# Transformer block: three softmax attention stages, gated experts, batch of eight

A Trainium2 kernel in raw Bass, and a series of changes to it. Each change is traced through the code, then its result is given.

`nc.Fori(0, B)` runs one batch element per trip, after a block that loads the weights and opens the first element. In each attention stage PE writes scores to the two `SCO` banks, DVE reduces them to `negmax`, and PE and DVE turn that into `mrow`, which SP copies into four rows of `qm` or one row of `qc`. PE then forms the transposed scores with that shift in the two `TRA` banks, ACT writes their exponentials to the two halves of `probs`, and PE multiplies them with the values into bank `OUT`. Expert products run beside stage 0 through banks `UP` and `DN`, with ACT, DVE and Pool making `h32`, `h_hi` and `h_lo`. Counting semaphores such as `score0`, `max0`, `trans0`, `exp0` and `pv0` order the engines, and `restart()` clears them with a barrier after each trip.

## The inputs

The reference program's inputs, by name, type and shape:

~~~text
L0_attn_x: float32 [8, 512, 128]
L0_attn_W_q: float32 [128, 128]
L0_attn_W_dkv: float32 [128, 32]
L0_attn_W_uk: float32 [32, 128]
L0_attn_W_uv: float32 [32, 128]
L0_attn_W_o: float32 [128, 128]
L0_attn_ln_gamma: float32 [32]
L0_attn_ln_beta: float32 [32]
L0_ffn_Wg: float32 [128, 8]
L0_ffn_bg: float32 [8]
L0_ffn_W1: float32 [8, 128, 512]
L0_ffn_b1: float32 [8, 512]
L0_ffn_W2: float32 [8, 512, 128]
L0_ffn_b2: float32 [8, 128]
L1_attn_cons_vec: float32 [16]
L1_attn_Wq: float32 [128, 128]
L1_attn_bq: float32 [128]
L1_attn_Wk: float32 [128, 128]
L1_attn_bk: float32 [128]
L1_attn_Wv: float32 [128, 128]
L1_attn_bv: float32 [128]
L1_attn_cg_W: float32 [128, 16]
L1_attn_cg_b: float32 [16]
L1_attn_am_W: float32 [16, 16]
L1_attn_am_b: float32 [16]
L1_attn_ca_Win: float32 [128, 384]
L1_attn_ca_bin: float32 [384]
L1_attn_ca_Wout: float32 [128, 128]
L1_attn_ca_bout: float32 [128]
L1_attn_mc_Win: float32 [128, 384]
L1_attn_mc_bin: float32 [384]
L1_attn_mc_Wout: float32 [128, 128]
L1_attn_mc_bout: float32 [128]
L1_attn_Wo: float32 [128, 128]
L1_attn_bo: float32 [128]
L1_ffn_w1_w: float32 [512, 128]
L1_ffn_w1_s: float32 [512]
L1_ffn_w2_w: float32 [512, 128]
L1_ffn_w2_s: float32 [512]
L1_ffn_h1_w: float32 [512, 512]
L1_ffn_h1_s: float32 [512]
L1_ffn_h2_w: float32 [512, 512]
L1_ffn_h2_s: float32 [512]
L1_ffn_w3_w: float32 [128, 512]
L1_ffn_w3_s: float32 [128]
~~~

## The kernel

This version passes the check below. Parts that the changes do not touch are left out, as marked.

~~~python
from contextlib import ExitStack
import numpy as np
import concourse.bass as bass
from concourse import mybir
P = 128
F32 = mybir.dt.float32
F16 = mybir.dt.float16
BF16 = mybir.dt.bfloat16
ACT = mybir.ActivationFunctionType
ALU = mybir.AluOpType
AX = mybir.AxisListType
B, T, D = 8, 512, 128
NC = T // P
NH, HD = 16, 8
NG, GH = 4, 4
MH, MD = 4, 32
E, HC = 8, 4
LAT = 32
EPS = 1e-5
CAUSAL_W = 0.7
META_W = (0.9 - 0.8) / 0.2 * 0.3
WIDE = [("l0_q", 128), ("l0_qr", 128), ("l0_o", 128), ("l1_q", 128), ("l1_k", 128), ("l1_v", 128),
        ("cg", 128), ("l1_o", 128), ("ca_q", 128), ("ca_k", 128), ("ca_v", 128), ("ca_o", 128),
        ("mc_q", 128), ("mc_k", 128), ("mc_v", 128), ("mc_o", 128), ("dkv", LAT), ("gate", E)]
COLS = [("bq", 1), ("bk", 1), ("ca_bq", 1), ("ca_bk", 1), ("mc_bq", 1), ("mc_bk", 1),
        ("ca_bo", 1), ("mc_bo", 1), ("cg_b", 1), ("am_b", 1), ("gamma", 1), ("beta", 1),
        ("b1", E * HC), ("s1", HC), ("s2", HC), ("hs1", HC), ("hs2", HC)]
ROWS = [("bv", 128), ("ca_bv", 128), ("mc_bv", 128), ("bo", 128), ("s3", 128), ("bg", E)]
CONST = [("ident", 128), ("mask", 128), ("maskT", 128), ("tri", E * E), ("cos", T), ("sin", T)]
SPLIT = [("W1", E * 512), ("W2", E * 512), ("F1", 512), ("F2", 512), ("G1", 2048), ("G2", 2048),
         ("F3", 512)]
def places(parts):
    at, out = 0, {}
    for name, n in parts:
        out[name] = (at, at + n)
        at += n
    return out, at
def constants():
    ident = np.eye(P, dtype=np.float32)
    q, k = np.arange(P)[:, None], np.arange(P)[None, :]
    mask = np.where(k > q, np.float32(-1e30), np.float32(0))
    e = np.arange(E)
    tri = np.broadcast_to((e[None, :] < e[:, None]).astype(np.float32).reshape(1, E * E), (P, E * E))
    half = HD // 2
    freq = (np.float32(1.0) / np.float32(10000.0) ** (np.arange(half, dtype=np.float32) / np.float32(half))).astype(np.float32)
    angle = (np.arange(T, dtype=np.float32)[:, None] * freq[None, :]).astype(np.float32)
    cos, sin = np.cos(angle).T, np.sin(angle).T
    cos_rows = np.tile(np.concatenate([cos, cos]), (NH, 1))
    sin_rows = np.tile(np.concatenate([-sin, sin]), (NH, 1))
    return np.ascontiguousarray(np.concatenate([ident, mask, mask.T, tri, cos_rows, sin_rows], axis=1), dtype=np.float32)
def build(nc, x_in, wide_in, lat_in, cols_in, rows_in, const_in, split_in, am_in, cons_in, b2_in, out):
    WIDE_AT, n_wide = places(WIDE)
    COLS_AT, n_cols = places(COLS)
    ROWS_AT, n_rows = places(ROWS)
    CONST_AT, n_const = places(CONST)
    SPLIT_AT, n_split = places(SPLIT)
    ctx = ExitStack()
    with ctx:
        def sb(name, shape, dt=F32):
            return ctx.enter_context(nc.sbuf_tensor(name, shape, dt))
        wide = sb("wide", [P, n_wide])
        latw = sb("latw", [LAT, 3 * 128])
        cols = sb("cols", [P, n_cols])
        rows = sb("rows", [P, n_rows])
        const = sb("const", [P, n_const])
        w_hi = sb("w_hi", [P, n_split], F16)
        w_lo = sb("w_lo", [P, n_split], F16)
        b2 = sb("b2", [E, 128])
        am = sb("am", [16, 128])
        cons = sb("cons", [16, 1])
        ident16 = sb("ident16", [P, P], F16)
        identb = sb("identb", [P, P], BF16)
        maskb = sb("maskb", [P, P], BF16)
        maskTb = sb("maskTb", [P, P], BF16)
        ones = sb("ones", [P, 32])
        neghalf = sb("neghalf", [P, NC])
        mod_bias = sb("mod_bias", [P, 1])
        half_s1 = sb("half_s1", [P, HC])
        s12 = sb("s12", [P, HC])
        ca_bo7 = sb("ca_bo7", [P, 1])
        mc_bo15 = sb("mc_bo15", [P, 1])
        def W(name):
            a, b = WIDE_AT[name]
            return wide[:, a:b]
        def V(name, i=0, n=P):
            a, _ = COLS_AT[name]
            return cols[0:n, a + i:a + i + 1]
        def R(name):
            a, b = ROWS_AT[name]
            return rows[:, a:b]
        def C(name):
            a, b = CONST_AT[name]
            return const[:, a:b]
        def part(w, name, i, n):
            a, _ = SPLIT_AT[name]
            return w[:, a + i * n:a + (i + 1) * n]
# ... lines 97 to 140 left out
        relay = nc.dram_tensor("relay", (2, 4, P, T), F16, kind="Internal").ap()
        psum = ctx.enter_context(nc.psum_tensor("banks", [P, 8, 512], F32))
        SCO, TRA, OUT, MIS, UP, DN = 0, 2, 4, 5, 6, 7
        TAIL = {48: [(1, 0)], 49: [(1, 1)], 50: [(1, 2), (0, 0)], 51: [(1, 3), (0, 1)], 52: [(0, 2)], 53: [(0, 3)]}
        PRO, POST = 0, 4
        NSPREAD, NMIX = 12 + 6, 6
        PRO1, SPAN = 4, {1: 10}
        LAG = 12
        NS = {0: 32, 1: 40, 2: 8}
        SCALE = {True: float(HD) ** -0.5, False: float(MD) ** -0.5}
        U = 8
        sems = {}
        def sem(name):
            if name not in sems:
                sems[name] = ctx.enter_context(nc.semaphore(name))
            return sems[name]
        stage = probs[:, :, :, :].rearrange("p a g t -> p a (g t)")
        s_stage = [ctx.enter_context(nc.semaphore(f"s_stage{n}")) for n in range(2)]
        s_in, s_split, s_free, s_set, s_am, s_one, s_zero, s_rows, s_half = (
            ctx.enter_context(nc.semaphore(n)) for n in ("s_in", "s_split", "s_free", "s_set", "s_am", "s_one", "s_zero", "s_rows", "s_half"))
        LOADS = [(at, min(GH * T, n_split - at)) for at in range(0, n_split, GH * T)]
        FIRST = 2 * HC
        REST = E * HC - FIRST
        def mm(bank, cols_, lhsT, rhs, start, stop, rows_=slice(0, P)):
            return nc.tensor.matmul(psum[rows_, bank, cols_], lhsT, rhs, start=start, stop=stop)
        def three(bank, cols_, parts):
# ... lines 167 to 173 left out
        def transpose_x(pe, L):
            pe.wait_ge(sem(f"xn{L}"), 1)
            for c in range(NC):
                last = nc.tensor.transpose(psum[:, MIS, c * P:(c + 1) * P], xn[:, c, :], C("ident"))
            last.then_inc(sem(f"xT_ps{L}"), 1)
            pe.wait_ge(sem(f"xT{L}"), 1)
        def project(bank, w, rhs, name):
            mm(bank, slice(0, T), w, rhs, True, True).then_inc(sem(name), 1)
        def values(bank, lhs, w, name, k=P):
            for c in range(NC):
                last = mm(bank, slice(c * P, (c + 1) * P), lhs[0:k, c * P:(c + 1) * P], w, True, True)
            last.then_inc(sem(name), 1)
        def chain_of(dve):
            count = [0]
            def link(ins):
                count[0] += 1
                ins.then_inc(sem("dve_chain"), 1)
                dve.wait_ge(sem("dve_chain"), count[0])
            return link
        def norm_stats(dve, link, src, n, tag):
# ... lines 194 to 199 left out
            link(ins)
            v.tensor_scalar(ve[:, :], mv[:, :, 1], EPS, None, ALU.add).then_inc(sem(f"ve{tag}"), 1)
            dve.wait_ge(sem(f"rstd{tag}"), 1)
        def normalise(dve, link, src, L):
            norm_stats(dve, link, lambda c: src[:, c, :], D, f"x{L}")
            for c in range(NC):
                ins = nc.vector.tensor_scalar(xn[:, c, :], src[:, c, :], mv[:, c, 0:1], rstd[:, c:c + 1],
                                              ALU.subtract, ALU.mult)
            ins.then_inc(sem(f"xn{L}"), 1)
        def split_x(dve, L):
            dve.wait_ge(sem(f"xh{L}"), 1)
            nc.vector.tensor_tensor(out=xl[:, :], in0=xT[:, :], in1=xh[:, :], op=ALU.subtract) \
                .then_inc(sem(f"xsplit{L}"), 1)
        def halves(link, src, w, at, name):
            link(nc.vector.tensor_copy(parts[:, w, at, :], src[:, :]))
            nc.vector.tensor_tensor(out=parts[:, w, at + 1, :], in0=src[:, :], in1=parts[:, w, at, :], op=ALU.subtract) \
                .then_inc(sem(name), 1)
# ... lines 217 to 225 left out
        def open_pe_lat(pe):
            pe.wait_ge(sem("latn"), 1)
            for c in range(NC):
                last = nc.tensor.transpose(psum[0:LAT, MIS, c * P:(c + 1) * P], latn[:, c, :], C("ident"))
            last.then_inc(sem("latT_ps"), 1)
        def open_pe_kv(pe):
            pe.wait_ge(sem("latT"), 1)
            pe.wait_ge(sem("rope_q"), 1)
            project(3, latw[:, 0:128], latT[:, :], "k_ps0")
            project(4, latw[:, 128:256], latT[:, :], "k_ps0")
            values(MIS, latT, latw[:, 256:384], "v_ps0", k=LAT)
        def open_dve_x(dve, link):
            dve.wait_ge(sem("x_in"), 16)
            normalise(dve, link, x_next, 0)
        def rope(dve, link, dst, ps, name):
# ... lines 241 to 243 left out
            link(v.tensor_tensor(out=t_b[:, :], in0=psum[:, 4, :], in1=C("sin"), op=ALU.mult))
            v.tensor_tensor(out=dst[:, :], in0=t_a[:, :], in1=t_b[:, :], op=ALU.add).then_inc(sem(name), 1)
            dve.wait_ge(sem(name), 1)
        def open_dve_lat(dve, link):
# ... lines 248 to 259 left out
        def open_dve_k(dve, link):
            rope(dve, link, k32, "k_ps0", "rope_k")
            halves(link, k32, 0, 2, "ksplit0")
# ... lines 263 to 278 left out
        def open_dve_gates(dve, link):
# ... lines 280 to 284 left out
            link(v.tensor_tensor(out=gates[:, :, :], in0=gates[:, :, :],
                                 in1=gsum[:, :].unsqueeze(2).broadcast_to([P, NC, E]), op=ALU.mult))
        def move(act, dst, bank, name, rows_=P, wait=None):
            act.wait_ge(sem(wait), 1)
            nc.scalar.activation(dst, psum[0:rows_, bank, :], ACT.Copy).then_inc(sem(name), 1)
        def take_x(act, L):
            move(act, xT[:, :], MIS, f"xT{L}", wait=f"xT_ps{L}")
            nc.scalar.activation(xh[:, :], psum[:, MIS, :], ACT.Copy).then_inc(sem(f"xh{L}"), 1)
        def open_act_lat(act):
            act.wait_ge(sem("latT_ps"), 1)
            nc.scalar.activation(latT[:, :], psum[0:LAT, MIS, :], ACT.Identity, scale=V("gamma", n=LAT),
                                 bias=V("beta", n=LAT)).then_inc(sem("latT"), 1)
# ... lines 297 to 302 left out
        def open_act_gates(act):
            act.wait_ge(sem("lg"), 1)
            nc.scalar.activation(gex[:, :, :], lg[:, :, :], ACT.Exp).then_inc(sem("gex"), 1)
        def first_up(pe, n, done):
            if n:
                pe.wait_ge(sem("relu"), done + n)
            three(UP, slice(0, T), [(part(w_hi, "W1", n, P), part(w_lo, "W1", n, P), xh[:, :], xl[:, :])]) \
                .then_inc(sem("up0"), 1)
        def first_relu(act, n, done):
            act.wait_ge(sem("up0"), done + n + 1)
            if n >= HC:
                act.wait_ge(sem("h_lo0"), done + n - HC + 1)
            nc.scalar.activation(h32[:, n % HC, :], psum[:, UP, :], ACT.Relu, bias=V("b1", n)).then_inc(sem("relu"), 1)
        def first_hi(dve, n, done):
            dve.wait_ge(sem("relu"), done + n + 1)
            nc.vector.tensor_copy(h_hi[:, n // HC, n % HC, :], h32[:, n % HC, :]).then_inc(sem("h_hi0"), 1)
        def first_lo(pool, n, done):
            pool.wait_ge(sem("h_hi0"), done + n + 1)
            nc.gpsimd.tensor_tensor(out=h_lo[:, n // HC, n % HC, :], in0=h32[:, n % HC, :], in1=h_hi[:, n // HC, n % HC, :],
                                    op=ALU.subtract).then_inc(sem("h_lo0"), 1)
        def inverse_root(pool, tag):
            pool.wait_ge(sem(f"ve{tag}"), 1)
            nc.gpsimd.tensor_tensor(out=rstd[:, :], in0=ve[:, :], in1=neghalf[:, :], op=ALU.pow) \
                .then_inc(sem(f"rstd{tag}"), 1)
        def load_x(sp, at):
            sp.dma_start(x_next[:, :, :], x_in[at].rearrange("b (c p) d -> p (b c) d", p=P)).then_inc(sem("x_in"), 16)
        def relayed(sp, w, first):
            sp.dma_start(relay[w, first:first + 2].rearrange("a p t -> p a t"), parts[:, w, first:first + 2, :]) \
                .then_inc(sem("relay1" if w else f"relay0_{first}"), 16)
        def spread_main(sp, L, n):
            sp.wait_ge(sem(f"qsplit{L}"), 1)
# ... lines 334 to 342 left out
            for g in range(GH):
                for j, a in enumerate((2, 3, 2)):
                    src = relay[0, a].rearrange("(m g d) t -> g d m t", g=GH, d=HD)[g]
                    sp.dma_start(kp[32 * g + j:32 * g + 32:4, g:NH:GH, :], src).then_inc(sem(f"spread{L}"), 16)
        def restart():
            numbers = sorted(s.num for s in sems.values())
            assert numbers == list(range(numbers[0], numbers[0] + len(numbers)))
            nc.sync.sem_clear(range(numbers[0], numbers[-1] + 1))
            nc.all_engine_barrier()
        with nc.Block() as block:
            @block.sync
            def _(sp):
                load_x(sp, slice(0, 1))
                for dst, src in ((const, const_in), (wide, wide_in), (cols, cols_in), (latw, lat_in),
                                 (b2, b2_in), (am, am_in), (cons, cons_in)):
                    sp.dma_start(dst[:, :], src).then_inc(s_in, 16)
                sp.dma_start(rows[:, :], rows_in.broadcast_to([P, n_rows])).then_inc(s_in, 16)
                for n, (a, w) in enumerate(LOADS):
                    if n >= 2:
                        sp.wait_ge(s_free, n - 1)
                    sp.dma_start(stage[:, n % 2, 0:w], split_in[:, a:a + w]).then_inc(s_stage[n % 2], 16)
                    if n == 0:
                        sp.wait_ge(s_one, 1)
                        sp.wait_ge(s_zero, 3)
                        for g in range(GH):
                            r = 32 * g + 3
                            sp.dma_start(kp[r:r + 1, g:NH:GH, :], kc[0:1, :, :]).then_inc(s_rows, 16)
                sp.wait_ge(s_rows, 16 * GH)
                sp.wait_ge(sem("spread0"), 16 * NSPREAD)
            @block.scalar
            def _(act):
                take_x(act, 0)
                act.wait_ge(s_in, 8 * 16)
                open_act_lat(act)
                act.wait_ge(s_zero, 4)
                open_act_v(act)
                for n, (a, w) in enumerate(LOADS):
                    if n == 2:
                        open_act_gates(act)
                    act.wait_ge(s_stage[n % 2], 16 * (n // 2 + 1))
                    nc.scalar.activation(w_hi[:, a:a + w], stage[:, n % 2, 0:w], ACT.Copy).then_inc(s_split, 1)
                    if n == 3:
                        spread_main(act, 0, 0)
                    if n:
                        first_relu(act, n - 1, 0)
                for n in range(len(LOADS) - 1, FIRST):
                    first_relu(act, n, 0)
            @block.vector
            def _(dve):
                nc.vector.memset(ones[:, :], 1.0)
                nc.vector.memset(neghalf[:, :], -0.5).then_inc(s_half, 1)
                nc.vector.memset(qs, 0.0)
                nc.vector.memset(kc, 1.0).then_inc(s_one, 1)
                dve.wait_ge(s_in, 8 * 16)
                nc.vector.tensor_copy(ident16[:, :], C("ident"))
                nc.vector.tensor_copy(identb[:, :], C("ident"))
                nc.vector.tensor_copy(maskb[:, :], C("mask"))
                nc.vector.tensor_copy(maskTb[:, :], C("maskT"))
                nc.vector.tensor_scalar(ca_bo7[:, :], V("ca_bo"), CAUSAL_W, None, ALU.mult)
                nc.vector.tensor_scalar(half_s1[:, :], cols[:, COLS_AT["s1"][0]:COLS_AT["s1"][1]], 0.5, None, ALU.mult)
                nc.vector.scalar_tensor_tensor(out=s12[:, :], in0=cols[:, COLS_AT["s1"][0]:COLS_AT["s1"][1]], scalar=0.5,
                                               in1=cols[:, COLS_AT["s2"][0]:COLS_AT["s2"][1]], op0=ALU.mult, op1=ALU.mult)
                nc.vector.tensor_scalar(mc_bo15[:, :], V("mc_bo"), META_W, None, ALU.mult)
                nc.vector.tensor_tensor(out=t_a[:, 0:1], in0=V("cg_b"), in1=V("am_b"), op=ALU.add).then_inc(s_set, 1)
                dve.wait_ge(s_set, 1)
                dve.wait_ge(s_am, 1)
                nc.vector.tensor_tensor(out=t_b[:, 0:1], in0=psum[:, 0, 0:1], in1=t_a[:, 0:1], op=ALU.add).then_inc(s_set, 1)
                dve.wait_ge(s_set, 2)
                nc.vector.tensor_scalar(mod_bias[:, :], t_b[:, 0:1], 0.5, None, ALU.mult).then_inc(s_set, 1)
                dve.wait_ge(s_set, 3)
                link = chain_of(dve)
                open_dve_x(dve, link)
                open_dve_lat(dve, link)
                open_dve_k(dve, link)
                for n, (a, w) in enumerate(LOADS):
                    if n == 2:
                        open_dve_rank(dve, link)
                        open_dve_gates(dve, link)
                    dve.wait_ge(s_split, n + 1)
                    nc.vector.tensor_tensor(out=w_lo[:, a:a + w], in0=stage[:, n % 2, 0:w], in1=w_hi[:, a:a + w],
                                            op=ALU.subtract).then_inc(s_free, 1)
                    if n:
                        first_hi(dve, n - 1, 0)
                for n in range(len(LOADS) - 1, FIRST):
                    first_hi(dve, n, 0)
            @block.tensor
            def _(pe):
                pe.wait_ge(s_in, 8 * 16)
                nc.tensor.matmul(psum[:, 0, 0:1], am[:, :], cons[:, :], start=True, stop=True).then_inc(s_am, 1)
                open_pe_x(pe)
                open_pe_lat(pe)
                open_pe_kv(pe)
                pe.wait_ge(s_free, 1)
                pe.wait_ge(sem("xsplit0"), 1)
                for n in range(FIRST):
                    first_up(pe, n, 0)
            @block.gpsimd
            def _(pool):
                nc.gpsimd.memset(vp[:, :, :, :], 0.0).then_inc(s_zero, 1)
                nc.gpsimd.memset(qm, 0.0).then_inc(s_zero, 1)
                nc.gpsimd.memset(kp[:, :, :], 0.0).then_inc(s_zero, 1)
                pool.wait_ge(s_zero, 3)
                nc.gpsimd.memset(vp[:, :, :, HD:HD + 1], 1.0).then_inc(s_zero, 1)
                pool.wait_ge(s_half, 1)
                inverse_root(pool, "x0")
                inverse_root(pool, "lat")
                for n in range(FIRST):
                    first_lo(pool, n, 0)
        restart()
        def main(st, gr):
            return st < 2 and gr < NG
        def width(st, c):
            return (P * (c + 1), P * c) if st == 0 else (T, 0)
        with nc.Fori(0, B) as i:
            with nc.Block() as block:
                @block.tensor
                def _(pe):
                    def score_unit(st, u):
                        gr, c, pair = u // U, (u % U) // 2, u % 2
                        if st == 1 and u == U * NG:
                            pe.wait_ge(sem("spread3"), 16 * NMIX)
                        kw, _ = width(st, c)
                        for s in range(2):
                            g = 2 * pair + s
                            if u:
                                pe.wait_ge(sem(f"max{st}"), 2 * u + s - 1)
                            if main(st, gr):
                                lhsT, rhs = qs[:, gr, c * P:(c + 1) * P], kp[:, GH * gr + g, 0:kw]
                            else:
                                lhsT, rhs = qc[0:96, g, c * P:(c + 1) * P], kc[0:96, g, 0:kw]
                            last = mm(SCO + s, slice(0, kw), lhsT, rhs, True, st != 0)
                            if st == 0:
                                last = mm(SCO + s, slice(kw - P, kw), identb[:, :], maskb[:, :], False, True)
                            last.then_inc(sem(f"score{st}"), 1)
                    def max_rows(st, gr):
                        pe.wait_ge(sem(f"max{st}"), 2 * U * (gr + 1))
                        if gr:
                            pe.wait_ge(sem(f"mrow{st}"), gr)
                        elif st == 2:
                            pe.wait_ge(sem("vp0"), 1)
                        for c in range(NC):
                            last = mm(MIS, slice(c * P, (c + 1) * P), negmax[:, gr, c, :], ident16[:, :], True, True,
                                      rows_=slice(0, GH))
                        last.then_inc(sem(f"mrow_ps{st}"), 1)
                    def trans_unit(st, u):
                        gr, c, pair = u // U, (u % U) // 2, u % 2
                        if st == 2 and u == 0:
                            for name in ("vc2", "rope_k"):
                                pe.wait_ge(sem(name), 1)
                        if u % U == 0:
                            pe.wait_ge(sem(f"qm{st}_{gr}"), 16 * (1 if main(st, gr) else MH))
                        _, q0 = width(st, c)
                        for s in range(2):
                            g = 2 * pair + s
                            if u:
                                pe.wait_ge(sem(f"exp{st}"), 2 * u + s - 1)
                            if main(st, gr):
                                lhsT, rhs = kp[:, GH * gr + g, c * P:(c + 1) * P], qm[:, gr, q0:T]
                            else:
                                lhsT, rhs = kc[0:97, g, c * P:(c + 1) * P], qc[0:97, g, q0:T]
                            last = mm(TRA + s, slice(q0, T), lhsT, rhs, True, st != 0)
                            if st == 0:
                                last = mm(TRA + s, slice(q0, q0 + P), identb[:, :], maskTb[:, :], False, True)
                            last.then_inc(sem(f"trans{st}"), 1)
                    def value_step(st, kk):
                        gr, c = kk // NC, kk % NC
                        pe.wait_ge(sem(f"exp{st}"), GH * (kk + 1))
                        if c == 0:
                            if gr:
                                pe.wait_ge(sem(f"osb{st}"), gr)
                            if st == 1 and gr == NG:
                                pe.wait_ge(sem("h32_1"), HC)
                        _, q0 = width(st, c)
                        for g in range(GH):
                            r = slice(32 * g, 32 * g + 32)
                            if main(st, gr):
                                lhsT = vp[:, c, GH * gr + g, :]
                            else:
                                lhsT = vc[:, c, MD * g:MD * (g + 1)]
                            last = mm(OUT, slice(q0, T), lhsT, probs[:, kk % 2, g, q0:T], c == 0, c == NC - 1, rows_=r)
                        if not main(st, gr):
                            for g in range(GH):
                                r = slice(32 * g, 32 * g + 32)
                                last = mm(DN, slice(q0, T), ones[:, :], probs[:, kk % 2, g, q0:T], c == 0, c == NC - 1, rows_=r)
                        last.then_inc(sem(f"pv{st}"), 1)
                    def attention(st, pieces, at={}):
# ... lines 529 to 532 left out
                        for s in range(slots):
# ... lines 534 to 552 left out
                            if k > 0 and k % 2 == 1 and k // 2 < n // 2:
                                value_step(st, k // 2)
                    def up0(e, hc):
                        n = e * HC + hc
                        if n > FIRST:
                            pe.wait_ge(sem("relu"), n - FIRST)
                        three(UP, slice(0, T), [(part(w_hi, "W1", n, P), part(w_lo, "W1", n, P), xh[:, :], xl[:, :])]) \
                            .then_inc(sem("up0"), 1)
# ... lines 561 to 582 left out
                    def heads_out(L, c):
                        pe.wait_ge(sem(f"osb{L}"), NG)
                        pe.wait_ge(sem(f"max{L}"), 2 * NS[L])
                        if c >= 2:
                            pe.wait_ge(sem(f"onorm{L}"), c - 1)
# ... lines 588 to 591 left out
                    def heads_back(L, c):
                        pe.wait_ge(sem(f"onorm{L}"), c + 1)
                        if c == 0:
                            pe.wait_ge(sem(f"mrow{L}"), NS[L] // U)
                        last = nc.tensor.transpose(psum[:, MIS, c * P:(c + 1) * P],
                                                   onorm[:, c, :, :].rearrange("p h d -> p (h d)"), C("ident"))
# ... lines 598 to 664 left out
                    def hidden2(o):
                        for ic in range(HC):
                            hidden(2, o, ic, "G2", 1)
# ... lines 668 to 691 left out
                    def first(n):
                        if n == 0:
                            pe.wait_ge(sem("y3_out"), 1)
                        first_up(pe, n, REST)
                    attention(2, [], at={U + 1: third, **{U + 5 + n: (lambda n=n: first(n)) for n in range(FIRST)}})
                    pe.wait_ge(sem("oc2"), 1)
                    project(0, W("mc_o"), oc[:, :], "mix_ps2")
                    pe.wait_ge(sem("ctx2"), 1)
                    for c in range(NC):
                        t = slice(c * P, (c + 1) * P)
                        last = mm(1, t, ctxT[:, t], W("l1_o"), True, True)
                    last.then_inc(sem("attn1"), 1)
                @block.vector
                def _(dve):
                    link = chain_of(dve)
                    v = nc.vector
                    def reduce_unit(st, u):
                        gr, c, pair = u // U, (u % U) // 2, u % 2
                        kw, _ = width(st, c)
                        dve.wait_ge(sem(f"score{st}"), 2 * u + 2)
                        v.tensor_reduce(negmax[:, gr, c, 2 * pair:2 * pair + 2], psum[:, SCO:SCO + 2, 0:kw],
                                        AX.X, ALU.max, negate=True).then_inc(sem(f"max{st}"), 2)
                    def max_out(st, gr):
                        dve.wait_ge(sem(f"mrow_ps{st}"), gr + 1)
                        if gr >= 2:
                            dve.wait_ge(sem(f"qm{st}_{gr - 2}"), 16)
                        v.tensor_copy(mrow[:, gr % 2, :], psum[0:GH, MIS, :]).then_inc(sem(f"mrow{st}"), 1)
                    def mixing_out(st):
                        dve.wait_ge(sem(f"pv{st}"), NS[st] // 2)
                        link(v.reciprocal(t_b[:, :], psum[:, DN, :]))
                        v.tensor_tensor(out=oc[:, :], in0=psum[:, OUT, :], in1=t_b[:, :], op=ALU.mult) \
                            .then_inc(sem(f"oc{st}"), 1)
                    def heads_norm(L, c):
                        dve.wait_ge(sem(f"oq_ps{L}"), c + 1)
                        bank = psum[:, SCO + c % 2, :].rearrange("p (h r) -> p h r", r=32)
                        link(v.reciprocal(rden[:, c, :], bank[:, :, HD]))
                        v.tensor_tensor(out=onorm[:, c, :, :], in0=bank[:, :, 0:HD],
# ... lines 729 to 731 left out
                    dve.wait_ge(sem("x_taken"), 1)
                    def hidden_hi(e, hc):
                        dve.wait_ge(sem("relu"), (e - 2) * HC + hc + 1)
                        if hc == 0:
                            dve.wait_ge(sem("down0"), e - 1)
                        v.tensor_copy(h_hi[:, e % 2, hc, :], h32[:, hc, :]).then_inc(sem("h_hi0"), 1)
                    def add_expert(e):
                        dve.wait_ge(sem("down0"), e + 1)
# ... lines 740 to 788 left out
                    xf = x[:, :, :].rearrange("p c d -> p (c d)")
                    v.tensor_tensor(out=xf, in0=xf, in1=psum[:, 0, :], op=ALU.add).then_inc(sem("xin1"), 1)
                    dve.wait_ge(sem("xin1"), 1)
                    normalise(dve, link, x, 1)
# ... lines 793 to 796 left out
                    v.scalar_tensor_tensor(out=q32[:, :], in0=psum[:, 0, :], scalar=V("bq"), in1=t_a[:, :],
                                           op0=ALU.add, op1=ALU.mult).then_inc(sem("q_out1"), 1)
                    dve.wait_ge(sem("q_out1"), 1)
                    halves(link, q32, 0, 0, "qsplit1")
# ... lines 801 to 836 left out
                    v.scalar_tensor_tensor(out=ctxT[:, :], in0=oT[:, :], scalar=1.0 - CAUSAL_W, in1=t_a[:, :],
                                           op0=ALU.mult, op1=ALU.add).then_inc(sem("ctx"), 1)
                    for name, tmp, at, split in (("mcq32", 0, 0, "qsplit2"), ("mck32", 1, 2, "ksplit2")):
                        dve.wait_ge(sem(name), 1)
# ... lines 841 to 850 left out
                    def third_out(dve, link):
# ... lines 852 to 858 left out
                        link(v.tensor_tensor(out=x[:, :, :], in0=x[:, :, :],
                                             in1=R("bo").unsqueeze(1).broadcast_to([P, NC, D]), op=ALU.add))
                    attention(2, [], at={2: open_dve_k, U + 2: open_dve_rank, U + 3: open_dve_gates, U + 4: third_out})
                    mixing_out(2)
                    dve.wait_ge(sem("mix2"), 1)
                    v.scalar_tensor_tensor(out=ctxT[:, :], in0=ctxT[:, :], scalar=1.0 - META_W, in1=t_a[:, :],
                                           op0=ALU.mult, op1=ALU.add).then_inc(sem("ctx2"), 1)
                    dve.wait_ge(sem("attn1"), 1)
                    v.tensor_tensor(out=xf, in0=xf, in1=psum[:, 1, :], op=ALU.add).then_inc(sem("x_out"), 1)
                @block.scalar
                def _(act):
                    a = nc.scalar
                    def exp_unit(st, u):
                        gr, c, pair = u // U, (u % U) // 2, u % 2
                        _, q0 = width(st, c)
                        kk = u // 2
                        if kk >= 2 and pair == 0:
                            act.wait_ge(sem(f"pv{st}"), kk - 1)
                        act.wait_ge(sem(f"trans{st}"), 2 * u + 2)
                        a.activation(probs[:, kk % 2, 2 * pair:2 * pair + 2, q0:T], psum[:, TRA:TRA + 2, q0:T],
                                     ACT.Exp, scale=SCALE[main(st, gr)]).then_inc(sem(f"exp{st}"), 2)
                    def out_group(st, gr):
                        act.wait_ge(sem(f"pv{st}"), NC * (gr + 1))
                        a.activation(osb[:, gr, :], psum[:, OUT, :], ACT.Copy).then_inc(sem(f"osb{st}"), 1)
                    def relu(e, hc):
                        act.wait_ge(sem("up0"), (e - 2) * HC + hc + 1)
                        if e > 2:
                            act.wait_ge(sem("h_lo0"), HC * (e - 3) + hc + 1)
                        a.activation(h32[:, hc, :], psum[:, UP, :], ACT.Relu, bias=V("b1", e * HC + hc)) \
                            .then_inc(sem("relu"), 1)
                    def attention(st, pieces, at={}):
                        n = NS[st]
                        slots = n + LAG + 3
                        done = 0
                        for s in range(slots):
                            if s in at:
                                at[s]()
# ... lines 896 to 925 left out
                    def take_projection(ps, bank, bias, tmp, w, at, name):
                        act.wait_ge(sem(ps), 1)
                        a.activation(osb[:, tmp, :], psum[:, bank, :], ACT.Identity, bias=V(bias))
                        a.activation(parts[:, w, at, :], psum[:, bank, :], ACT.Identity, bias=V(bias)).then_inc(sem(name), 1)
                    take_x(act, 1)
                    act.wait_ge(sem("mod_ps"), 1)
                    a.activation(t_a[:, :], psum[:, 1, :], ACT.Tanh, scale=0.5, bias=mod_bias[:, :]).then_inc(sem("mod_e"), 1)
                    act.wait_ge(sem("mod_e"), 1)
                    take_projection("k_ps1", 2, "bk", 2, 0, 2, "k32_1")
                    take_projection("caq_ps", 3, "ca_bq", 0, 1, 0, "caq32")
                    take_projection("cak_ps", 4, "ca_bk", 1, 1, 2, "cak32")
                    def silu_e(o):
                        act.wait_ge(sem("g1a"), o + 1)
                        if o:
                            act.wait_ge(sem("h32_1"), o)
                        a.activation(t_b[:, :], psum[:, UP, :], ACT.Tanh, scale=half_s1[:, o:o + 1]).then_inc(sem("silu_e"), 1)
                    for o in range(HC):
                        silu_e(o)
                        act.wait_ge(sem("h32_1"), o + 1)
                        a.activation(h_hi[:, 0, o, :], h32[:, o, :], ACT.Copy).then_inc(sem("g_hi"), 1)
                    def gelu(n):
                        act.wait_ge(sem("up_free"), HC * n)
                        a.activation(h32[:, :, :], h32[:, :, :], ACT.Gelu).then_inc(sem("gelu"), 1)
                    def gelu_hi(n, o, dst):
                        act.wait_ge(sem("gelu"), n)
                        a.activation(h_hi[:, dst, o, :], h32[:, o, :], ACT.Copy).then_inc(sem("gelu_hi"), 1)
# ... lines 952 to 954 left out
                    act.wait_ge(sem("mix_ps1"), 1)
                    a.activation(t_a[:, :], psum[:, OUT, :], ACT.Identity, scale=CAUSAL_W, bias=ca_bo7[:, :]).then_inc(sem("mix1"), 1)
                    take_projection("mcq_ps", 0, "mc_bq", 0, 1, 0, "mcq32")
                    take_projection("mck_ps", 1, "mc_bk", 1, 1, 2, "mck32")
                    take_x(act, 0)
                    open_act_lat(act)
                    open_act_v(act)
                    gelu(2)
                    for o in range(HC):
                        gelu_hi(2, o, 0)
                    open_act_gates(act)
                    attention(2, [], at={U + 5 + n: (lambda n=n: first_relu(act, n, REST)) for n in range(FIRST)})
                    act.wait_ge(sem("mix_ps2"), 1)
                    a.activation(t_a[:, :], psum[:, 0, :], ACT.Identity, scale=META_W, bias=mc_bo15[:, :]).then_inc(sem("mix2"), 1)
                @block.gpsimd
                def _(pool):
                    for n in range(FIRST, E * HC):
                        e, hc = n // HC, n % HC
                        pool.wait_ge(sem("h_hi0"), n - FIRST + 1)
                        nc.gpsimd.tensor_tensor(out=h_lo[:, e % 2, hc, :], in0=h32[:, hc, :], in1=h_hi[:, e % 2, hc, :],
                                                op=ALU.subtract).then_inc(sem("h_lo0"), 1)
                    inverse_root(pool, "x1")
                    for name, tmp, w, at, split in (("k32_1", 2, 0, 2, "ksplit1"), ("caq32", 0, 1, 0, "qsplit3"),
                                                    ("cak32", 1, 1, 2, "ksplit3")):
                        pool.wait_ge(sem(name), 1)
                        nc.gpsimd.tensor_tensor(out=parts[:, w, at + 1, :], in0=osb[:, tmp, :], in1=parts[:, w, at, :],
                                                op=ALU.subtract).then_inc(sem(split), 1)
                    for o in range(HC):
                        pool.wait_ge(sem("g_hi"), o + 1)
                        ins = nc.gpsimd.tensor_tensor(out=h_lo[:, 0, o, :], in0=h32[:, o, :], in1=h_hi[:, 0, o, :],
                                                      op=ALU.subtract)
                    ins.then_inc(sem("hsplit1"), 1)
                    def gelu_lo(n, dst):
                        for o in range(HC):
                            pool.wait_ge(sem("gelu_hi"), HC * (n - 1) + o + 1)
                            ins = nc.gpsimd.tensor_tensor(out=h_lo[:, dst, o, :], in0=h32[:, o, :], in1=h_hi[:, dst, o, :],
                                                          op=ALU.subtract)
                        ins.then_inc(sem(f"hsplit{n + 1}"), 1)
                    gelu_lo(1, 1)
                    inverse_root(pool, "x0")
                    inverse_root(pool, "lat")
                    gelu_lo(2, 0)
                    for n in range(FIRST):
                        first_lo(pool, n, REST)
                @block.sync
                def _(sp):
                    def spread_mixing(n, st):
                        sp.wait_ge(sem(f"qsplit{n}"), 1)
                        sp.wait_ge(sem(f"ksplit{n}"), 1)
                        relayed(sp, 1, 0)
                        relayed(sp, 1, 2)
                        if st == 2:
                            sp.wait_ge(sem("trans1"), 2 * NS[1])
                        sp.wait_ge(sem("relay1"), 32 * st)
                        for j, (a, b) in enumerate(((0, 2), (0, 3), (1, 2))):
                            for w, part_ in ((0, a), (1, b)):
                                sp.dma_start(qkc[32 * j:32 * j + 32, w, :, :],
                                             relay[1, part_].rearrange("(h d) t -> d h t", d=MD)).then_inc(sem(f"spread{n}"), 16)
                    def max_rows(st, gr):
                        sp.wait_ge(sem(f"mrow{st}"), gr + 1)
                        if main(st, gr):
                            sp.dma_start(qm[3:P:32, gr, :], mrow[:, gr % 2, :]).then_inc(sem(f"qm{st}_{gr}"), 16)
                        else:
                            for h in range(MH):
                                sp.dma_start(qc[96:97, h, :], mrow[h:h + 1, gr % 2, :]).then_inc(sem(f"qm{st}_{gr}"), 16)
                    sp.wait_ge(sem("x_taken"), 1)
                    load_x(sp, bass.ds(i + 1, 1))
                    for gr in range(NG):
                        max_rows(0, gr)
                    spread_main(sp, 1, 0)
                    spread_mixing(3, 1)
                    for gr in range(NG + 1):
                        max_rows(1, gr)
                    spread_mixing(2, 2)
                    max_rows(2, 0)
                    spread_main(sp, 0, 1)
                    sp.wait_ge(sem("x_out"), 1)
                    sp.dma_start(out[bass.ds(i, 1)].rearrange("b (c p) d -> p (b c) d", p=P), x[:, :, :]).then_inc(sem("stored"), 16)
                    sp.wait_ge(sem("spread0"), 16 * NSPREAD)
                    sp.wait_ge(sem("stored"), 16)
            restart()
def kernel(**inputs):
# ... lines 1037 to 1042 left out
    def swapped(w):
        return w.reshape(w.shape[0], NH, 2, HD // 2)[:, :, ::-1].reshape(w.shape[0], 128)
# ... lines 1045 to 1051 left out
    def column(v):
        return v.reshape(-1, 128).T
    def padded(v):
        z = _np.zeros((128, 1), f32)
        z[:v.shape[0], 0] = v
        return z
# ... lines 1058 to 1064 left out
    def chunks(w):
        return w.reshape(-1, 128, w.shape[-1]).transpose(1, 0, 2).reshape(128, -1)
# ... lines 1067 to 1076 left out
    args = {n: nc.dram_tensor(n, v.shape, _mybir.dt.from_np(v.dtype), kind="ExternalInput").ap() for n, v in arrays.items()}
    out = nc.dram_tensor("out", (B, T, D), F32, kind="ExternalOutput").ap()
# ... lines 1079 to 1082 left out
~~~

## The check

Each version is built for the chip and then run in the instruction-level simulator with its race detector on. The run must end, and the outputs must be finite and agree with the reference within bounds. A version can fail by a data race (a PSUM bank conflict among them), a semaphore race, a deadlock, NaN or inf, wrong values, a read of memory that it has not written, or a refusal by the build. The simulator fills memory that was never written with NaN and refuses most reads of bytes that still belong to an earlier tile.

## Change 1, to the kernel above

~~~diff
--- before.py
+++ after.py
@@ -470,9 +470,7 @@
                                 lhsT, rhs = qs[:, gr, c * P:(c + 1) * P], kp[:, GH * gr + g, 0:kw]
                             else:
                                 lhsT, rhs = qc[0:96, g, c * P:(c + 1) * P], kc[0:96, g, 0:kw]
-                            last = mm(SCO + s, slice(0, kw), lhsT, rhs, True, st != 0)
-                            if st == 0:
-                                last = mm(SCO + s, slice(kw - P, kw), identb[:, :], maskb[:, :], False, True)
+                            last = mm(SCO + s, slice(0, kw), lhsT, rhs, True, True)
                             last.then_inc(sem(f"score{st}"), 1)
                     def max_rows(st, gr):
                         pe.wait_ge(sem(f"max{st}"), 2 * U * (gr + 1))
~~~

The stage-0 score matmul in `score_unit` becomes a single start-and-stop matmul, and the second matmul that added `maskb` to the diagonal block is removed. Two things are to be checked: whether a `negmax` taken over scores that include later keys still serves as the shift for the masked exponentials in `probs`, and whether each `score0` increment still marks a complete `SCO + s` bank.

`width` gives query chunk `c` of stage 0 the keys `0:P * (c + 1)`, so at most 127 later keys, all in the diagonal block, enter the maximum. `trans_unit` still adds `maskTb` on `q0:q0 + P`, so their `probs` become 0. `negmax` travels through `mrow` to `qm[3:P:32, gr, :]`, and the ones in row `32 * g + 3` of `kp` add it equally to every key of a query. A larger maximum cannot make an allowed exponential overflow. Column `HD` of `vp`, set to 1.0, sums the same `probs` for the reciprocal in `heads_norm`, so the common factor cancels. Emptying a row would take a raw gap near 87 / 0.354 = 246 in an eight-term dot product.

Each bank now gets one matmul over `0:kw` with start set, which by the Trainium skill's PSUM page overwrites what those columns held. It carries the increment, two per unit. Unit `u + 1` first awaits `max0` at `2 * u + 1`, so `score0` at `2 * u + 2` counts exactly the matmuls through unit `u`. Both banks are then complete.

Verdict: it passes the check.

Result: the version passed the check.

## Change 2, to the kernel above

~~~diff
--- before.py
+++ after.py
@@ -874,9 +874,10 @@
                         kk = u // 2
                         if kk >= 2 and pair == 0:
                             act.wait_ge(sem(f"pv{st}"), kk - 1)
-                        act.wait_ge(sem(f"trans{st}"), 2 * u + 2)
-                        a.activation(probs[:, kk % 2, 2 * pair:2 * pair + 2, q0:T], psum[:, TRA:TRA + 2, q0:T],
-                                     ACT.Exp, scale=SCALE[main(st, gr)]).then_inc(sem(f"exp{st}"), 2)
+                        for s in range(2):
+                            act.wait_ge(sem(f"trans{st}"), 2 * u + s + 1)
+                            a.activation(probs[:, kk % 2, 2 * pair + s, q0:T], psum[:, TRA + s, q0:T],
+                                         ACT.Exp, scale=SCALE[main(st, gr)]).then_inc(sem(f"exp{st}"), 1)
                     def out_group(st, gr):
                         act.wait_ge(sem(f"pv{st}"), NC * (gr + 1))
                         a.activation(osb[:, gr, :], psum[:, OUT, :], ACT.Copy).then_inc(sem(f"osb{st}"), 1)
~~~

`exp_unit` now runs one activation per `TRA` bank, each waiting for its own `trans{st}` count and adding 1 to `exp{st}`, in place of one activation over both banks. Two things are to be checked: whether `exp{st}` at `2 * u + s - 1` in `trans_unit` means bank `TRA + s` has been read, and whether `GH * (kk + 1)` in `value_step` covers every `probs` slice it reads.

The matmul that finishes bank `TRA + s` of unit `u` is increment `2 * u + s + 1` of `trans{st}`, the value each activation awaits. The activation that reads `TRA + s` in unit `u - 1` is increment `2 * (u - 1) + s + 1`, which equals `2 * u + s - 1`. At `u` = 1 PE therefore awaits 1 before `TRA` and 2 before `TRA + 1`. The Trainium skill's PSUM page states that ScalarE's queue is strict FIFO and that matmuls complete in program order, so both counts rise in code order. PE may refill `TRA` while ACT reads `TRA + 1`, but these are different banks.

Chunk `kk` consists of units `2 * kk` and `2 * kk + 1`. Their four activations write slots `2 * pair + s` = 0, 1, 2, 3 over `q0:T` and supply increments 4kk + 1 to 4kk + 4. `GH * (kk + 1)` is the last of them, so every slice is written before `value_step` reads it. The `pv{st}` wait at `kk - 1` still precedes the loop of pair 0, so `probs[:, kk % 2]` is rewritten only after chunk `kk - 2` was consumed.

Verdict: it passes the check.

Result: the version passed the check.

## Change 3, on top of change 2

~~~diff
--- before.py
+++ after.py
@@ -708,9 +708,11 @@
                     def reduce_unit(st, u):
                         gr, c, pair = u // U, (u % U) // 2, u % 2
                         kw, _ = width(st, c)
-                        dve.wait_ge(sem(f"score{st}"), 2 * u + 2)
-                        v.tensor_reduce(negmax[:, gr, c, 2 * pair:2 * pair + 2], psum[:, SCO:SCO + 2, 0:kw],
-                                        AX.X, ALU.max, negate=True).then_inc(sem(f"max{st}"), 2)
+                        for s in range(2):
+                            dve.wait_ge(sem(f"score{st}"), 2 * u + s + 1)
+                            g = 2 * pair + s
+                            v.tensor_reduce(negmax[:, gr, c, g:g + 1], psum[:, SCO + s, 0:kw],
+                                            AX.X, ALU.max, negate=True).then_inc(sem(f"max{st}"), 1)
                     def max_out(st, gr):
                         dve.wait_ge(sem(f"mrow_ps{st}"), gr + 1)
                         if gr >= 2:
~~~

`reduce_unit` now runs one `tensor_reduce` per `SCO` bank, each writing one `negmax` column and adding 1 to `max{st}`, in place of one reduce over both banks. Two things are to be checked: whether the `negmax` column `g:g + 1` receives the maximum of head `g`, and whether `max{st}` at `2 * u + s - 1` in `score_unit` means bank `SCO + s` has been read.

`score_unit` puts head `g = 2 * pair + s` into bank `SCO + s`, over columns `0:kw`. The new loop computes the same `g` and reduces `psum[:, SCO + s, 0:kw]` along `AX.X` into the single column `negmax[:, gr, c, g:g + 1]`. It first awaits `score{st}` at `2 * u + s + 1`, which is that bank's own increment. Each column thus receives its head's negated maximum, and the two passes write disjoint columns.

Each reduce adds 1 to `max{st}`, so the read of `SCO + s` in unit `u - 1` is increment `2 * u + s - 1`, the value PE awaits before refilling that bank. The Trainium skill's PSUM page gives VectorE a strict FIFO queue and matmuls program-order completion, so neither count runs ahead of the bank it names. Refilling `SCO` while DVE reads `SCO + 1` touches different banks.

A unit still adds 2 in total. Eight units give 16 per group, which meets `2 * U * (gr + 1)` in `max_rows`. The second score of unit `u` awaits only `2 * u`, already supplied by unit `u - 1`, so DVE's wait for it is met.

Verdict: it passes the check.

Result: the version passed the check.

## Change 4, on top of change 3

~~~diff
--- before.py
+++ after.py
@@ -876,10 +876,9 @@
                         kk = u // 2
                         if kk >= 2 and pair == 0:
                             act.wait_ge(sem(f"pv{st}"), kk - 1)
-                        for s in range(2):
-                            act.wait_ge(sem(f"trans{st}"), 2 * u + s + 1)
-                            a.activation(probs[:, kk % 2, 2 * pair + s, q0:T], psum[:, TRA + s, q0:T],
-                                         ACT.Exp, scale=SCALE[main(st, gr)]).then_inc(sem(f"exp{st}"), 1)
+                        act.wait_ge(sem(f"trans{st}"), 2 * u + 2)
+                        a.activation(probs[:, kk % 2, 2 * pair:2 * pair + 2, q0:T], psum[:, TRA:TRA + 2, q0:T],
+                                     ACT.Exp, scale=SCALE[main(st, gr)]).then_inc(sem(f"exp{st}"), 2)
                     def out_group(st, gr):
                         act.wait_ge(sem(f"pv{st}"), NC * (gr + 1))
                         a.activation(osb[:, gr, :], psum[:, OUT, :], ACT.Copy).then_inc(sem(f"osb{st}"), 1)
~~~

`exp_unit` goes back to one activation over both `TRA` banks, waiting for `trans{st}` at `2 * u + 2` and adding 2 to `exp{st}`, while `reduce_unit` stays split. Two things are to be checked: whether the waits between `trans_unit` and `exp_unit` can always be met, and whether each `exp{st}` value awaited by `trans_unit` and `value_step` implies that the banks and `probs` slices concerned are finished.

`trans_unit` awaits `exp{st}` at `2 * u - 1` before bank `TRA` and at `2 * u` before `TRA + 1`; unit 0 awaits neither. The activation of unit `u - 1` raises the count from `2 * u - 2` to `2 * u`, which releases both. Nothing between the two matmuls asks for unit `u`'s own exponentials, so `trans{st}` reaches `2 * u + 2`. The `pv{st}` wait at `kk - 1` rests on `value_step(st, kk - 2)`, whose own `exp{st}` wait needs units only through `2 * kk - 3`. Every dependence leads to an earlier unit, so these waits form no circle.

The count moves in twos, so a wait for `2 * u - 1` passes only at `2 * u`, when the activation over `TRA:TRA + 2` is complete and both banks are read. Unit `u + 1` cannot start its matmuls before `exp{st}` passes `2 * u + 1`, so no later unit fills the count early. Units `2 * kk` and `2 * kk + 1` write slots 0 and 1, then 2 and 3, and end at 4kk + 4, which is `GH * (kk + 1)`. All four slices are finished there.

Verdict: it passes the check.

Result: the version passed the check.

## Change 5, on top of change 3

~~~diff
--- before.py
+++ after.py
@@ -26,7 +26,7 @@
         ("ca_bo", 1), ("mc_bo", 1), ("cg_b", 1), ("am_b", 1), ("gamma", 1), ("beta", 1),
         ("b1", E * HC), ("s1", HC), ("s2", HC), ("hs1", HC), ("hs2", HC)]
 ROWS = [("bv", 128), ("ca_bv", 128), ("mc_bv", 128), ("bo", 128), ("s3", 128), ("bg", E)]
-CONST = [("ident", 128), ("mask", 128), ("maskT", 128), ("tri", E * E), ("cos", T), ("sin", T)]
+CONST = [("ident", 128), ("mask", 128), ("tri", E * E), ("cos", T), ("sin", T)]
 SPLIT = [("W1", E * 512), ("W2", E * 512), ("F1", 512), ("F2", 512), ("G1", 2048), ("G2", 2048),
          ("F3", 512)]
 def places(parts):
@@ -47,7 +47,7 @@
     cos, sin = np.cos(angle).T, np.sin(angle).T
     cos_rows = np.tile(np.concatenate([cos, cos]), (NH, 1))
     sin_rows = np.tile(np.concatenate([-sin, sin]), (NH, 1))
-    return np.ascontiguousarray(np.concatenate([ident, mask, mask.T, tri, cos_rows, sin_rows], axis=1), dtype=np.float32)
+    return np.ascontiguousarray(np.concatenate([ident, mask, tri, cos_rows, sin_rows], axis=1), dtype=np.float32)
 def build(nc, x_in, wide_in, lat_in, cols_in, rows_in, const_in, split_in, am_in, cons_in, b2_in, out):
     WIDE_AT, n_wide = places(WIDE)
     COLS_AT, n_cols = places(COLS)
@@ -69,9 +69,8 @@
         am = sb("am", [16, 128])
         cons = sb("cons", [16, 1])
         ident16 = sb("ident16", [P, P], F16)
-        identb = sb("identb", [P, P], BF16)
-        maskb = sb("maskb", [P, P], BF16)
-        maskTb = sb("maskTb", [P, P], BF16)
+        mask_row = sb("mask_row", [P, T], BF16)
+        masked = sb("masked", [P, T], BF16)
         ones = sb("ones", [P, 32])
         neghalf = sb("neghalf", [P, NC])
         mod_bias = sb("mod_bias", [P, 1])
@@ -395,9 +394,8 @@
                 nc.vector.memset(kc, 1.0).then_inc(s_one, 1)
                 dve.wait_ge(s_in, 8 * 16)
                 nc.vector.tensor_copy(ident16[:, :], C("ident"))
-                nc.vector.tensor_copy(identb[:, :], C("ident"))
-                nc.vector.tensor_copy(maskb[:, :], C("mask"))
-                nc.vector.tensor_copy(maskTb[:, :], C("maskT"))
+                nc.vector.memset(mask_row[:, 0:T - P], 0.0)
+                nc.vector.tensor_copy(mask_row[:, T - P:T], C("mask"))
                 nc.vector.tensor_scalar(ca_bo7[:, :], V("ca_bo"), CAUSAL_W, None, ALU.mult)
                 nc.vector.tensor_scalar(half_s1[:, :], cols[:, COLS_AT["s1"][0]:COLS_AT["s1"][1]], 0.5, None, ALU.mult)
                 nc.vector.scalar_tensor_tensor(out=s12[:, :], in0=cols[:, COLS_AT["s1"][0]:COLS_AT["s1"][1]], scalar=0.5,
@@ -470,9 +468,7 @@
                                 lhsT, rhs = qs[:, gr, c * P:(c + 1) * P], kp[:, GH * gr + g, 0:kw]
                             else:
                                 lhsT, rhs = qc[0:96, g, c * P:(c + 1) * P], kc[0:96, g, 0:kw]
-                            last = mm(SCO + s, slice(0, kw), lhsT, rhs, True, st != 0)
-                            if st == 0:
-                                last = mm(SCO + s, slice(kw - P, kw), identb[:, :], maskb[:, :], False, True)
+                            last = mm(SCO + s, slice(0, kw), lhsT, rhs, True, True)
                             last.then_inc(sem(f"score{st}"), 1)
                     def max_rows(st, gr):
                         pe.wait_ge(sem(f"max{st}"), 2 * U * (gr + 1))
@@ -500,13 +496,14 @@
                                 lhsT, rhs = kp[:, GH * gr + g, c * P:(c + 1) * P], qm[:, gr, q0:T]
                             else:
                                 lhsT, rhs = kc[0:97, g, c * P:(c + 1) * P], qc[0:97, g, q0:T]
-                            last = mm(TRA + s, slice(q0, T), lhsT, rhs, True, st != 0)
-                            if st == 0:
-                                last = mm(TRA + s, slice(q0, q0 + P), identb[:, :], maskTb[:, :], False, True)
+                            last = mm(TRA + s, slice(q0, T), lhsT, rhs, True, True)
                             last.then_inc(sem(f"trans{st}"), 1)
                     def value_step(st, kk):
                         gr, c = kk // NC, kk % NC
-                        pe.wait_ge(sem(f"exp{st}"), GH * (kk + 1))
+                        if st == 0:
+                            pe.wait_ge(sem("causal"), kk + 1)
+                        else:
+                            pe.wait_ge(sem(f"exp{st}"), GH * (kk + 1))
                         if c == 0:
                             if gr:
                                 pe.wait_ge(sem(f"osb{st}"), gr)
@@ -711,6 +708,11 @@
                         for s in range(2):
                             dve.wait_ge(sem(f"score{st}"), 2 * u + s + 1)
                             g = 2 * pair + s
+                            if st == 0:
+                                v.tensor_tensor_reduce(masked[:, 0:kw], psum[:, SCO + s, 0:kw], mask_row[:, T - kw:T],
+                                                       -1.0, 3e38, ALU.add, ALU.min, negmax[:, gr, c, g:g + 1]) \
+                                    .then_inc(sem("max0"), 1)
+                                continue
                             v.tensor_reduce(negmax[:, gr, c, g:g + 1], psum[:, SCO + s, 0:kw],
                                             AX.X, ALU.max, negate=True).then_inc(sem(f"max{st}"), 1)
                     def max_out(st, gr):
@@ -971,11 +973,26 @@
                     a.activation(t_a[:, :], psum[:, 0, :], ACT.Identity, scale=META_W, bias=mc_bo15[:, :]).then_inc(sem("mix2"), 1)
                 @block.gpsimd
                 def _(pool):
+                    def causal(kk):
+                        q0 = P * (kk % NC)
+                        pool.wait_ge(sem("exp0"), GH * (kk + 1))
+                        block = probs[:, kk % 2, :, q0:q0 + P]
+                        nc.gpsimd.affine_select(block, block, [[0, GH], [1, P]], ALU.is_ge, zero, base=0,
+                                                channel_multiplier=-1).then_inc(sem("causal"), 1)
+                    zero = pool.to_reg(0.0)
+                    n_low = E * HC - FIRST
+                    done = 0
                     for n in range(FIRST, E * HC):
+                        while done < 16 and (done * 2 + 5) * n_low <= (n - FIRST) * 38:
+                            causal(done)
+                            done += 1
                         e, hc = n // HC, n % HC
                         pool.wait_ge(sem("h_hi0"), n - FIRST + 1)
                         nc.gpsimd.tensor_tensor(out=h_lo[:, e % 2, hc, :], in0=h32[:, hc, :], in1=h_hi[:, e % 2, hc, :],
                                                 op=ALU.subtract).then_inc(sem("h_lo0"), 1)
+                    while done < 16:
+                        causal(done)
+                        done += 1
                     inverse_root(pool, "x1")
                     for name, tmp, w, at, split in (("k32_1", 2, 0, 2, "ksplit1"), ("caq32", 0, 1, 0, "qsplit3"),
                                                     ("cak32", 1, 1, 2, "ksplit3")):
~~~

Stage-0 masking leaves the matmuls: a `tensor_tensor_reduce` adds `mask_row` for the maximum, and a GpSimd `affine_select` zeroes the later keys in the diagonal blocks of `probs` before `value_step`. Two things are to be checked: whether successive stage-0 writes of `masked` in `reduce_unit` are ordered as the race detector requires, and whether Pool's order of `causal` and `h_lo` steps lets every wait on `causal`, `exp0` and `h_hi0` be met.

In stage 0 both passes of `for s in range(2)` name `masked[:, 0:kw]` as output; at unit 0 that is `masked[:, 0:128]` twice. The first pass awaits `score0` at 1 and adds 1 to `max0`. The second awaits `score0` at 2, and no line between them waits on `max0`. PE does not carry the order either: at `u` = 0 `score_unit` skips its `max{st}` wait, and at a later unit bank `SCO + 1` awaits `2 * u`, which excludes the first reduce of unit `u`. The second write of `masked` is therefore unordered after the first, a data race at unit 0. `masked` is introduced here and only written, so a chip would lose no value by it.

On Pool, with `n_low` = 24 and `FIRST` = 8, `(done * 2 + 5) * n_low <= (n - FIRST) * 38` first holds at `n` = 12, so four `h_lo` steps precede `causal(0)`, which awaits `exp0` at 4. That count needs `trans_unit`, whose wait on `qm0_0` leads back through `mrow0` to `max0` at 16. Both unit-0 writes come before any `causal` step, so the race is met first.

Verdict: it fails with a data race.

Result: the version failed with a data race.

~~~text
RaceCondition: Single-core race (core 0)
WRITE(masked) without proper synchronization with prior op WRITE(masked) which is DVE instruction #84, but this WRITE is only synchronized with DVE instructions through #83.
Prior Instruction I-2242 : DVE TENSOR_TENSOR_REDUCE_ADD_MIN wait:S[score0]>=1 out=[dt.bfloat16@masked_set:[[512, 128], [1, 128]], dt.float16@negmax_set:[[96, 128], [1, 1]]] in=[dt.float32@banks_set:[[4096, 128], [1, 128]], dt.bfloat16@mask_row_set+384:[[512, 128], [1, 128]], 300000000000000000000000000000000000000, -1] isa_opcode=174 verify=True op_name=TENSOR_TENSOR_REDUCE_ADD_MIN rd1_en=True subdim=0 shape=CustomDveShape.TTSS imm2=0.0 row=1 perf_max=0 stateful=False 
[cut]
~~~
